# A change to a kernel

A Trainium2 kernel in raw Bass. Each change is traced through the code before it is run; then its result is given, and at the end why.

## The inputs

From the reference program:

~~~python
kernel_name = 'mk_adj_preln_d1_adj_r2_b2a7dd'
_drawn_inputs = setup_inputs
def setup_inputs(seed: int=0):
    np.random.seed(seed)
    _w = jnp.asarray
    def _rec_inputs():
        import jax
        import jax.numpy as jnp
        _gk = jax.random.key(seed)
        x = 7.22e-05 + 1 * jax.random.normal(jax.random.fold_in(_gk, 1), (4096, 512), jnp.float32)
        _a = jax.random.bernoulli(jax.random.fold_in(_gk, 2), 0.00195312, (4096, 4096))
        _a = jnp.logical_or(_a, jnp.swapaxes(_a, -1, -2))
        _a = jnp.logical_or(_a, jnp.eye(4096, dtype=bool))
        _af = _a.astype(jnp.float32)
        adj = _af
        return (x, adj)
    x, adj = _rec_inputs()
    def _L0_gnn_setup():
        import jax, jax.numpy as jnp
        import numpy as np
        N = 4096
        D = 512
        key = jax.random.key(seed)
        ks = jax.random.split(key, 13)
        w_scale = 1.0 / np.sqrt(D)
        inp = {'query': jax.random.normal(ks[0], (N, D), dtype=jnp.float32), 'key': jax.random.normal(ks[1], (N, D), dtype=jnp.float32), 'value': jax.random.normal(ks[2], (N, D), dtype=jnp.float32), 'adj_matrix': jax.random.randint(ks[3], (N, N), 0, 2).astype(jnp.float32), 'Wq': jax.random.normal(ks[4], (D, D), dtype=jnp.float32) * w_scale, 'bq': jax.random.normal(ks[5], (D,), dtype=jnp.float32) * 0.01, 'Wk': jax.random.normal(ks[6], (D, D), dtype=jnp.float32) * w_scale, 'bk': jax.random.normal(ks[7], (D,), dtype=jnp.float32) * 0.01, 'Wv': jax.random.normal(ks[8], (D, D), dtype=jnp.float32) * w_scale, 'bv': jax.random.normal(ks[9], (D,), dtype=jnp.float32) * 0.01, 'Wm': jax.random.normal(ks[10], (D, D), dtype=jnp.float32) * w_scale, 'bm': jax.random.normal(ks[11], (D,), dtype=jnp.float32) * 0.01}
        return inp
    _L0_gnn_all = _L0_gnn_setup()
    _L0_gnn_in = {k: v for k, v in _L0_gnn_all.items() if k in ('key', 'value', 'Wq', 'bq', 'Wk', 'bk', 'Wv', 'bv', 'Wm', 'bm')}
    del _L0_gnn_all
    return {'x': x, 'adj': adj, 'L0_gnn_key': _L0_gnn_in['key'], 'L0_gnn_value': _L0_gnn_in['value'], 'L0_gnn_Wq': _L0_gnn_in['Wq'], 'L0_gnn_bq': _L0_gnn_in['bq'], 'L0_gnn_Wk': _L0_gnn_in['Wk'], 'L0_gnn_bk': _L0_gnn_in['bk'], 'L0_gnn_Wv': _L0_gnn_in['Wv'], 'L0_gnn_bv': _L0_gnn_in['bv'], 'L0_gnn_Wm': _L0_gnn_in['Wm'], 'L0_gnn_bm': _L0_gnn_in['bm']}
def setup_inputs(seed=0):
    import zlib
    import numpy as np
    out = dict(_drawn_inputs(seed))
    spreads = {}
    factors = {'L0_gnn_bq': 64.0, 'L0_gnn_bk': 64.0, 'L0_gnn_bv': 6.089, 'L0_gnn_bm': 5.69}
    for name, (base, spread) in spreads.items():
        noise = np.random.default_rng([zlib.crc32(name.encode()), seed]).standard_normal(out[name].shape)
        drawn = base * np.exp(spread * noise) if base else spread * noise
        out[name] = jnp.asarray(drawn.astype(out[name].dtype))
    for name, factor in factors.items():
        out[name] = (out[name] * factor).astype(out[name].dtype)
    return out
~~~

## The kernel

This version passes the check below. Parts that the changes do not touch are left out, as marked.

~~~python
import concourse.bass as bass
from concourse import mybir
from contextlib import ExitStack
def adjacency_attention(nc, x, adj, key, value, Wq, bq, Wk, bk, Wv, bv, Wm, bm, out):
    fp32 = mybir.dt.float32
    fp16 = mybir.dt.float16
    bf16 = mybir.dt.bfloat16
    i32 = mybir.dt.int32
    ALU = mybir.AluOpType
    ACT = mybir.ActivationFunctionType
    X = mybir.AxisListType.X
    ABSMAX = bass.bass_isa.ReduceOp.absmax
# ... lines 13 to 18 left out
    NC = M // CW
    NB = N // P
    STEPS = NB * NC
    PASS = 2 * NC
    NPASS = STEPS // PASS
    LAG_P = 9
# ... lines 25 to 35 left out
    with ctx:
        def sb(name, shape, dt=fp32):
            return ctx.enter_context(nc.sbuf_tensor(name, shape, dt))
        def sem(name):
            return ctx.enter_context(nc.semaphore(name))
# ... lines 41 to 44 left out
        A_sb = sb("A_sb", [P, 2, ND, D], fp16)
        B_sb = sb("B_sb", [P, 2, ND, D], fp16)
        xq = sb("xq", [P, D])
        ho = sb("ho", [P, 2, ND, P], fp16)
        osb = sb("osb", [P, D])
        xr = sb("xr", [P, D])
        qT = sb("qT", [P, 2, 2, ND, P], fp16)
        pT = sb("pT", [P, 2, 2, CM, P], fp16)
        ph = sb("ph", [P, 2, CW], fp16)
        row = sb("row", [P, 2, D], fp16)
# ... lines 55 to 62 left out
        tb = early[:, :].bitcast(fp16).rearrange("p (h n) -> p h n", h=2)
# ... lines 64 to 70 left out
        UNITS = [(5, 4), (7, 6)]
        FACTORS = [(w, f) for w in range(len(UNITS)) for f in ("B11", "B21", "B22", "T1", "T2", "T3", "T4")]
        kt = nc.dram_tensor("key_factors", [len(FACTORS), P, 4 * CW], fp16, kind="Internal")
# ... lines 74 to 84 left out
        S = [bank("S0"), bank("S1")]
# ... lines 86 to 105 left out
        RING = [W[0], O[0], O[1], M0]
        ROUND = {0: [W[0], O[0], O[1], S[0]], 1: [W[0], O[0], O[1], S[0]], 2: [W[0], O[0], O[1], S[1]]}
        B_BANKS = [M1, W[0], O[1], M0]
        def bank_of(n):
            if FILLS[n] == "B":
                return B_BANKS[n - FILLS.index("B")]
            return ROUND.get(n // ND, RING)[n % ND]
        def pair_of_banks(n):
            h = 1 if FILLS[n] == "B" else n % ND // 2
            return R[:, 2 * h:2 * h + 2, :].rearrange("p b n -> p (b n)")
        def last_in_bank(n):
            return max((k for k in range(n) if bank_of(k) is bank_of(n)), default=None)
        def read_by_act(n):
            return FILLS[n] == "Wm^T"
        def reads(n, by_act):
            return sum(read_by_act(k) == by_act for k in range(n + 1))
        def last_fill(what):
            return max(n for n, f in enumerate(FILLS) if f == what)
        V_SQUARES = [0, 0, 0, 1, 2, 3, 4, 6, 10]
        V_TILES = [0] * 10 + [4 * n for n in range(1, 9)]
        def v_tiles(s, half):
            if not (isinstance(s.t, int) and s.t < len(V_TILES) - 1):
                return range(0)
            a, b = V_TILES[s.t], V_TILES[s.t + 1]
            middle = (a + b + 1) // 2
            return range(a, middle) if half == 0 else range(middle, b)
        HS = 512.0
        def k_stage(g):
            return Kbuf[:, g * 2048:(g + 1) * 2048].rearrange("p (j d) -> p j d", j=CM)
        def k_pair(g, half, s, n=1):
            at = (g * 2 + half) * ND * CW + s * CW
            return Kbuf[:, :].bitcast(fp16)[:, at:at + n * CW]
        V_PARTS = [(g * CM, CM) for g in range(NC - 1)] + [(M // P - 4, 2), (M // P - 2, 1), (M // P - 1, 1)]
        WM_STEP, SUM_STEP, BIAS_STEP, B_STEPS, B_OUT = 6, 7, 10, {7: 0, 8: 1, 9: 2, 10: 3}, (10, 11)
        VB_LARGEST, VB_SCALES = 8, 9
        V_LOADS = [(2,), (3,), (4, 5), (6, 7, 8, 9)]
        def v_stage(j, n=1):
            if j >= M // P - 2:
                return (xr, osb)[j - (M // P - 2)][:, :]
            return Vbuf[:, (j + 2) * D:(j + 2 + n) * D]
        def v_pair(j, half):
            at = (2 * j + half) * D
            return Vbuf[:, :].bitcast(fp16)[:, at:at + D]
        FIRST_ORDER, SECOND_ORDER = [0, 1, 2, 3, 5, 4, 7, 6], [4, 0, 5, 1, 6, 2, 7, 3]
        SECOND_PROBS = [4, 5, 6, 7, 0, 1, 2, 3]
        UNIT, NU, MAKE_STEP, FIRST = 4, len(UNITS), 19, 4
        RING_Q, MIX_Q = (4, 5, 6), 7
        def group_at(i, j):
            if isinstance(i, int) and i + j // PASS <= 0:
                return j % NC
            return (FIRST_ORDER if j % PASS < NC else SECOND_ORDER)[j % NC]
        def probs_group_at(i, j):
            return group_at(i, j) if isinstance(i, int) and i + j // PASS <= 0 or j % PASS < NC else SECOND_PROBS[j % NC]
        def tile_of(i, j):
            return z_slot(j // NC % 2, group_at(i, j))
        def probs_of(i, u):
            return z_slot(u // NC % 2, probs_group_at(i, u))
        def ring(q, h, s):
            at = UNIT * 2 * ND * CW + (q * 4 + h * 2 + s) * CW
            return Kbuf[:, :].bitcast(fp16)[:, at:at + CW]
        def ring_slot(q):
            at = UNIT * 2 * ND * CW + q * 4 * CW
            return Kbuf[:, :].bitcast(fp16)[:, at:at + 4 * CW]
        def z_slot(p, g):
            return Zbuf[:, p, g * CW:(g + 1) * CW]
        SUM_U, SUM_W = [z_slot(1, one) for one, _ in UNITS], [z_slot(1, two) for _, two in UNITS]
        FULLS = [z_slot(0, 4), z_slot(0, 5)]
        mixes = Zbuf[:, 0, (NC - 2) * CW:NC * CW]
        qS = ring_slot(MIX_Q).rearrange("p (h s n) -> p h s n", h=2, s=2 * ND)
        XF = W[0]
        CHAIN = {"T1": 3, "T2": 2, "T4": 2, "T3": 3}
        PIECES = [(w, t, s) for w in range(NU) for s in range(2) for t in CHAIN]
        HEAD = {1: (1, 2, 3, 4, 4, 5), 2: (8, 9, 10, 11, 11, 12), 3: (14, 15, 16, 17, 17, 18),
                4: (21, 22, 23, 24, 24, 25), 5: (29, 30, 31, 32, 32, 33), 6: (37, 38, 39, 40, None, 41)}
        def chain_before(m):
            return sum(CHAIN[t] for _, t, _ in PIECES[:m])
        def top_bank(what):
            return {"A": W[1], "VB": O[0]}.get(what, M1)
        def blk(ap, s):
            return ap[:, s * P:(s + 1) * P]
        w_in = [sem(f"w_in{k}") for k in range(ND)]
        m_in, wv_in, bm_in = sem("m_in"), sem("wv_in"), sem("bm_in")
        b_in = sem("b_in")
        k_in = [sem(f"k_in{g}") for g in range(NC)]
        v_in = [sem(f"v_in{g}") for g in range(len(V_PARTS))]
        x_in = sem("x_in")
        x2_in = sem("x2_in")
        adj_in = [sem(f"adj_in{s}") for s in range(ADJ_SLOTS)]
        stored = sem("stored")
        ident_ready = sem("ident_ready")
        bcol_mm, bcol, bdot_ready, w_part = sem("bcol_mm"), sem("bcol"), sem("bdot_ready"), sem("w_part")
# ... lines 197 to 207 left out
        ones_ready = sem("ones_ready")
        k_sum = sem("k_sum")
        k_sum2 = sem("k_sum2")
        dot_done, mix_ready, units_ready, first_units = sem("dot_done"), sem("mix_ready"), sem("units_ready"), sem("first_units")
        k_small = sem("k_small")
        v_small = sem("v_small")
        v_sum = sem("v_sum")
        ounit_ready = sem("ounit_ready")
        v_hi = sem("v_hi")
        v_ready = sem("v_ready")
        v_scaled = sem("v_scaled")
        v_ready2 = sem("v_ready2")
        bn_ready = sem("bn_ready")
        stats_ready = sem("stats_ready")
        var_ready = sem("var_ready")
        root_ready = sem("root_ready")
        rstd_ready = sem("rstd_ready")
        h_hi = sem("h_hi")
        h_split, h_in = sem("h_split"), sem("h_in")
        o_hi, o_split, o_in = sem("o_hi"), sem("o_split"), sem("o_in")
        q_split, q_in = sem("q_split"), sem("q_in")
        xn_ready, xs_ready = sem("xn_ready"), sem("xs_ready")
        xT_done = sem("xT_done")
        hT_ready = sem("hT_ready")
        qp_done = sem("qp_done")
        q_small = sem("q_small")
        q_scaled = sem("q_scaled")
        qTp_done = sem("qTp_done")
        q_hi = sem("q_hi")
        q_ready = sem("q_ready")
        scores_done = sem("scores_done")
        z1_ready = sem("z1_ready")
        abs_ready = sem("abs_ready")
        drop_ready = sem("drop_ready")
        cmax_ready = sem("cmax_ready")
        rowmax_ready = sem("rowmax_ready")
        smax_ready = sem("smax_ready")
        exp_done = sem("exp_done")
        pT_in = [sem(f"pT_in{s}") for s in range(2)]
        pT_spare = [sem(f"pT_spare{s}") for s in range(2)]
        last_row, last_T, last_hi, last_lo = sem("last_row"), sem("last_T"), sem("last_hi"), sem("last_lo")
        p_hi = sem("p_hi")
        p_lo = sem("p_lo")
        pv_done = sem("pv_done")
        split_seen, slot_seen = sem("split_seen"), sem("slot_seen")
        rsum_ready = sem("rsum_ready")
        outp_done = sem("outp_done")
        xr_ready = sem("xr_ready")
        res_ready = sem("res_ready")
        kb_stored, kt_stored = sem("kb_stored"), sem("kt_stored")
        kept_in, kr_in = sem("kept_in"), {q: sem(f"kr_in{q}") for q in RING_Q}
        x_step, kt_hi, kt_lo = sem("x_step"), sem("kt_hi"), sem("kt_lo")
        s_steps, s_made, s_hi, s_ready = sem("s_steps"), sem("s_made"), sem("s_hi"), sem("s_ready")
        unit_mm, p1_ready, mixed, y_ready = sem("unit_mm"), sem("p1_ready"), sem("mixed"), sem("y_ready")
        Q_SMALL = 5
        TOPS = {"A": 1, "K0": 2, "K1": 3, "K2": 4, "K3": 5, "VB": 6}
        KPAIRS = {"K0": (0, 1), "K1": (1, 2), "K2": (2, 3), "K3": (3, 4)}
        def wait(eng, s, v):
            if not (isinstance(v, int) and v <= 0):
                eng.wait_ge(s, v)
        class Step:
            def __init__(self, i, j):
                self.t, self.j, self.c, self.p = PASS * i + j, j, j % NC, (j // NC) % 2
                self.b = 2 * i + j // NC
                fixed = isinstance(i, int)
                t, b = (self.t, self.b) if fixed else (PASS + j, 2 + j // NC)
                late = fixed and i > 0
                self.has_scores = not late or t < STEPS
                self.has_max = t >= 1 and (not late or t - 1 < STEPS)
                self.has_P = t >= LAG_P and (not late or t - LAG_P < STEPS)
                self.has_V = t >= LAG_V and (not late or t - LAG_V < STEPS)
                self.i = i
                def row_at(stage, steady):
                    if fixed and self.t < 42:
                        found = [n + 1 for n in HEAD if HEAD[n][stage] == self.t]
                        return found[0] if found else None
                    if not steady:
                        return None
                    n = self.b + (3 if self.c >= 5 else 2)
                    return n if not late or n <= NB else None
                self.stats = row_at(0, self.c == 5)
                self.halves_h = row_at(1, self.c == 6)
                self.turned = row_at(2, self.c == 7)
                self.projected = row_at(3, self.c == 7)
                self.scaled = row_at(4, j in (0, NC + 4))
                self.halves_q = row_at(5, j in (0, NC + 1))
                self.has_next = not late or b + 1 < NB
                self.has_exp = b >= 1 and (not late or b - 1 < NB)
                self.has_out = b >= 2 and (not late or b - 2 < NB)
                self.more_adj = not late or t + ADJ_SLOTS < STEPS
                self.more_x = self.halves_q is not None and (not late or self.halves_q < NB)
                self.pair = NPAIR * 2 * i + (j - LAG_P) // 2
                self.p_turn = PASS // 2 * i + (j - LAG_P + 1) // 2
                self.p_before = PASS // 2 * i + (j - LAG_P) // 2
                self.v_turn = PASS // 2 * i + (j - LAG_V) // 2
                self.g = group_at(i, j)
                self.in_slot = NC * (j // NC) + (self.g if fixed and i == 1 else (FIRST_ORDER, SECOND_PROBS)[j // NC].index(self.g))
                self.strassen = self.has_scores and (not fixed or i >= FIRST - 1)
                self.unit, self.w = None, 0
                if self.strassen and UNIT <= j < NC:
                    self.w, self.unit = (j - UNIT) // 2, (j - UNIT) % 2
                elif self.strassen and j >= NC and j % 2 == 0:
                    self.w, self.unit = (j - NC) // 4, 2 + (j - NC) // 2 % 2
                self.nth = i - (FIRST - 1)
                self.prefetch = self.strassen and (not fixed or i < NPASS - 1)
                self.making = self.t - MAKE_STEP if fixed and MAKE_STEP - 1 <= self.t < MAKE_STEP + 2 * len(PIECES) else None
                self.adj_n = (PASS // ADJ_SLOTS) * i + j // ADJ_SLOTS
        def by_pool(j):
            return j % 4 == 3 and j > 3
        def in_pairs(eng, j):
            n = sum(by_pool(k) == by_pool(j) for k in range(j + 1))
            eng.wait_ge(v_ready2 if by_pool(j) else v_ready, n)
        LAST = LAG_V + 5
        SECOND_ROW = 9
        def second(s):
            u = s.j - LAG_P
            return u % 2 == 1 and not (isinstance(s.t, int) and s.t - LAG_P < SECOND_ROW)
        def spare(u):
            return isinstance(u, int) and u >= STEPS - NC and u // 2 % 2 == 0
        def spares(u):
            return sum(spare(k) for k in range(u % 2, u, 2)) if isinstance(u, int) else 0
        def slot_of(u, turn):
            if spare(u):
                return adjb[:, turn, :].bitcast(fp16).rearrange("p (h m n) -> p h m n", h=2, m=CM)
            return pT[:, turn, :, :, :]
        def landed(eng, u, turn, before):
            if spare(u):
                wait(eng, pT_spare[turn], 16 * (spares(u) + before))
            else:
                wait(eng, pT_in[turn], 16 * (u // 2 - spares(u) + before))
        def last_out(s):
            return isinstance(s.t, int) and s.b - 2 == NB - 1
        def rows_p(s):
            if spare(s.t - LAG_P):
                return qT[:, (s.j - LAG_P) % 2, :, :, :].rearrange("p h s n -> p h (s n)")
            return osb[:, :].bitcast(fp16).rearrange("p (h n) -> p h n", h=2) if second(s) else ph[:, :, :]
        def run(engine, step):
            for i in range(FIRST):
                for j in range(PASS):
                    step(Step(i, j))
            with engine.Fori(FIRST, NPASS - 1) as i:
                for j in range(PASS):
                    step(Step(i, j))
            for j in range(PASS):
                step(Step(NPASS - 1, j))
            for j in range(LAST):
                step(Step(NPASS, j))
        block = ctx.enter_context(nc.Block())
        @block.sync
        def _(sp):
            def load_adj(b, c, slot):
                sp.dma_start(adjb[:, slot, :], adj[bass.ds(b * P, P), c * CW:(c + 1) * CW])\
                    .then_inc(adj_in[slot], 16)
            kv = key.rearrange("(g j p) d -> g p j d", p=P, j=CM)
            vv = value.rearrange("(j p) d -> p j d", p=P)
            wqv, wkv = [w.rearrange("(p k) d -> p k d", k=ND) for w in (Wq, Wk)]
            for k in range(ND):
                sp.dma_start(Wq_sb[:, k, :], wqv[:, k, :]).then_inc(w_in[k], 16)
                sp.dma_start(Wk_sb[:, k, :], wkv[:, k, :]).then_inc(w_in[k], 16)
            sp.dma_start(xq[:, :], x[0:P, :]).then_inc(x_in, 16)
            for g in range(NC):
                if g == ADJ_TURN:
                    for t in range(ADJ_SLOTS):
                        load_adj(0, t, t)
                sp.dma_start(k_stage(g), kv[g, :, :, :]).then_inc(k_in[g], 16)
            def load_factor(what, q):
                sp.dma_start(ring_slot(q), kt[FACTORS.index(what), :, :]).then_inc(kr_in[q] if q in kr_in else kept_in, 16)
            def h_T(s):
                wait(sp, h_split, s.turned - 1)
                sp.sem_inc(split_seen, 1)
                wait(sp, outp_done, s.turned - 4)
                sp.sem_inc(slot_seen, 1)
                sp.dma_start_transpose(ho[:, :, :, :].rearrange("p h s n -> p (h s) n"), row[:, :, :].rearrange("p h d -> p (h d)"))\
                    .then_inc(h_in, 16)
            def load_values(parts):
                for g in parts:
                    j, m = V_PARTS[g]
                    sp.dma_start(v_stage(j, m).rearrange("p (j d) -> p j d", j=m), vv[:, j:j + m, :]).then_inc(v_in[g], 16)
            sp.dma_start(Wm_sb, Wm.rearrange("(k p) d -> p k d", p=P)).then_inc(m_in, 16)
            sp.dma_start(Wv_sb, Wv.rearrange("(p k) d -> p k d", k=ND)).then_inc(wv_in, 16)
            load_values([0, 1])
            sp.wait_ge(dot_done, 1)
            sp.dma_start(xq[:, :], x[P:2 * P, :]).then_inc(x_in, 16)
            sp.dma_start(obias[:, :], bm.partition_broadcast(P)).then_inc(bm_in, 16)
            def step(s):
                rows = row[:, :, :].rearrange("p h d -> p (h d)")
                if s.turned is not None and not (isinstance(s.t, int) and s.t < PASS):
                    h_T(s)
                if s.strassen and s.j == 5:
                    wait(sp, scores_done, s.t)
                    load_factor((1, "B21"), 4)
                if s.strassen and s.j == 6:
                    wait(sp, unit_mm, 6 * s.nth + 3)
                    load_factor((1, "T1"), 5)
                    wait(sp, scores_done, s.t)
                    load_factor((1, "B22"), 6)
                if s.strassen and s.j == 7:
                    sp.wait_ge(kt_stored, 16 * 2 * len(PIECES))
                    wait(sp, scores_done, s.t)
                    load_factor((0, "T3"), 4)
                if s.strassen and s.j == 8:
                    wait(sp, scores_done, s.t)
                    load_factor((1, "T3"), 6)
                if s.strassen and s.j == 9:
                    wait(sp, scores_done, s.t)
                    load_factor((1, "T4"), 4)
                if s.has_scores and s.more_adj:
                    wait(sp, z1_ready, s.t + 1)
                    sp.sem_inc(slot_seen, 1)
                    load_adj(s.b + (s.c + ADJ_SLOTS) // NC, group_at(s.i, s.j + ADJ_SLOTS), s.j % ADJ_SLOTS)
                if s.turned is not None and isinstance(s.t, int) and s.t < PASS:
                    h_T(s)
                if s.has_P:
                    u = s.j - LAG_P
                    wait(sp, p_lo, s.t - LAG_P + 1)
                    sp.sem_inc(split_seen, 1)
                    turn = s.t - LAG_P
                    if not isinstance(s.t, int) or turn < STEPS - NC:
                        wait(sp, pv_done, s.t - LAG_P - 1)
                    elif turn >= STEPS - NC + 2:
                        wait(sp, pv_done, turn - 3)
                    sp.sem_inc(slot_seen, 1)
                    sp.dma_start_transpose(slot_of(turn, u % 2).rearrange("p h m n -> p (h m) n"),
                                           rows_p(s).rearrange("p h n -> p (h n)"))\
                        .then_inc(pT_spare[u % 2] if spare(turn) else pT_in[u % 2], 16)
                if s.making is not None:
                    if s.making >= 0:
                        (w, t, part), half = PIECES[s.making // 2], s.making % 2
                        dst = kt[FACTORS.index((w, t)), :, :].rearrange("p (h s n) -> p h s n", h=2, s=2)
                        sp.wait_ge(kt_lo, s.making + 1)
                        sp.dma_start(dst[:, :, part, half * 256:(half + 1) * 256], tb[:, :, :]).then_inc(kt_stored, 16)
                if s.c == 4 and s.has_out and not last_out(s):
                    wait(sp, o_split, s.b - 1)
                    sp.sem_inc(split_seen, 1)
                    if s.has_next:
                        wait(sp, qp_done, s.b + 2)
                        sp.sem_inc(slot_seen, 1)
                    sp.dma_start_transpose(ho[:, :, :, :].rearrange("p h s n -> p (h s) n"), rows).then_inc(o_in, 16)
                if s.halves_q is not None:
                    wait(sp, q_split, s.halves_q - 1)
                    sp.sem_inc(split_seen, 1)
                    wait(sp, scores_done, NC * (s.halves_q - 2))
                    sp.sem_inc(slot_seen, 1)
                    sp.dma_start_transpose(qT[:, 1 - s.p, :, :, :].rearrange("p h s n -> p (h s) n"), rows).then_inc(q_in, 16)
                    if s.more_x:
                        sp.dma_start(xq[:, :], x[bass.ds(s.halves_q * P, P), :]).then_inc(x_in, 16)
                first_out = isinstance(s.t, int) and s.b == 2
                if s.c == first_out and s.has_out:
                    o = s.b - 2
                    if first_out:
                        in_pairs(sp, M // P - 2)
                    wait(sp, stored, 16 * o)
                    sp.dma_start(xr[:, :], x[bass.ds(o * P, P), :]).then_inc(x2_in, 16)
                if isinstance(s.t, int) and s.t < len(V_LOADS):
                    load_values(V_LOADS[s.t])
                if s.making is not None:
                    if s.making in (1, 3, 5, 7, 9, 11):
                        w, k = divmod(s.making // 2, 3)
                        factor, g, at = (("B11", UNITS[w][0], 0), ("B21", UNITS[w][0], 2), ("B22", UNITS[w][1], 2))[k]
                        raw = Kbuf[:, :].bitcast(fp16)[:, g * 2 * ND * CW:(g + 1) * 2 * ND * CW]\
                            .rearrange("p (h n) -> p h n", h=2)[:, :, at * CW:(at + 2) * CW]
                        sp.dma_start(kt[FACTORS.index((w, factor)), :, :].rearrange("p (h n) -> p h n", h=2), raw).then_inc(kb_stored, 16)
                kept = [(0, "B11"), (0, "T2"), (1, "B11"), (1, "T2")]
                if isinstance(s.t, int) and s.t in (43, 44, 45, 48):
                    k = (43, 44, 45, 48).index(s.t)
                    if k == 0:
                        sp.wait_ge(kb_stored, 16 * 3 * NU)
                        sp.wait_ge(x_step, chain_before(8))
                        sp.wait_ge(scores_done, 43)
                    sp.wait_ge(kt_stored, 16 * (28 if k == 3 else 16))
# ... lines 478 to 501 left out
        def _(pool):
# ... lines 503 to 565 left out
            def row_mixes(i):
                nth = i - (FIRST - 1)
                wait(pool, q_in, 16 * (2 * i + 1))
                wait(pool, p_lo, PASS * (i - 1) + NC)
# ... lines 570 to 581 left out
            def step(s):
# ... lines 583 to 615 left out
                if isinstance(s.t, int) and s.t == STEPS - PASS:
# ... lines 617 to 625 left out
        def _(pe):
# ... lines 627 to 667 left out
            def bank_of_next():
# ... lines 669 to 672 left out
                elif bank_of(fill) is S[1]:
# ... lines 674 to 772 left out
            def step(s):
                if s.has_scores:
# ... lines 775 to 786 left out
                    elif s.unit == 0:
# ... lines 788 to 793 left out
                    elif s.unit == 1:
# ... lines 795 to 797 left out
                    elif s.unit == 2:
# ... lines 799 to 832 left out
                if s.has_V:
                    jw = s.j - LAG_V
                    if isinstance(s.t, int) and s.t - LAG_V >= STEPS - NC:
                        landed(pe, s.t - LAG_V, jw % 2, 1)
                    else:
                        wait(pe, pT_in[jw % 2], 16 * (s.v_turn + 1))
                    if jw % NC == 0:
                        wait(pe, o_split, s.b - 2)
                        if isinstance(s.t, int) and s.t < LAG_V + PASS:
# ... lines 842 to 847 left out
                    for m in range(CM):
                        if s.unit == 0 and m == 1:
                            wait(pe, kr_in[4], 64 * s.nth + 16 * (s.w + 1))
                            wait(pe, p1_ready, NU * s.nth + s.w + 1)
                            unit_product(S[s.j % 2], qT[:, 0, :, 2:4, :], 4, False).then_inc(scores_done, 1)
                        if s.unit == 1 and m == CM - 1:
                            wait(pe, mixed, 2 * NU * s.nth + 2 * s.w + 2)
# ... lines 855 to 857 left out
                        last = split_product(O[(jw // NC) % 2][:, :], [slot_of(s.t - LAG_V, jw % 2)[:, h, m, :] for h in range(2)],
                                             [v_pair(tile, h) for h in range(2)],
                                             jw % NC == 0 and m == 0, jw % NC == NC - 1 and m == CM - 1)
                    last.then_inc(pv_done, 1)
                if s.projected is not None:
                    if isinstance(s.t, int) and s.t < NC:
                        pe.wait_ge(k_small, 4 * NPAIR)
                    elif isinstance(s.t, int) and s.t < PASS:
# ... lines 866 to 894 left out
        def _(act):
# ... lines 896 to 951 left out
            square_key(1, 1)
            square_key(2, 2)
            h_T(1, 0)
            act.wait_ge(a_small, 4)
            for s in range(ND):
                high_of(A_sb[:, 0, s, :], ast[:, 4:5])
            act.wait_ge(aside_mm, 1)
            nc.scalar.activation(qbias[:, :], S[1][:, :], ACT.Copy).then_inc(aside_read, 1)
            act.wait_ge(aside_mm, 2)
            nc.scalar.activation(qk, once, ACT.Copy).then_inc(aside_read, 1)
            square_key(3, 3)
            key_high(0)
            square_key(4, 4)
            q_high(1, 0)
            square_key(5, 5)
            key_high(1)
            def square_value(g):
                j, m = V_PARTS[g]
                act.wait_ge(v_in[g], 16)
                if g > 0:
                    act.wait_ge(v_sum, g)
                else:
                    act.wait_ge(aside_mm, 3)
                scrap = pT[:, :, :, :, :].rearrange("p a b m n -> p (a b m n)").bitcast(bf16)[:, 0:m * D]
                nc.scalar.activation(scrap, v_stage(j, m), ACT.Square, accum_out=vsum[:, g:g + 1]).then_inc(v_sum, 1)
            def value_high(j):
                if j == 0:
                    act.wait_ge(v_small, 4)
                if j >= 2:
                    in_pairs(act, j - 2)
                if by_pool(j):
                    act.wait_ge(v_scaled, sum(by_pool(k) for k in range(j + 1)))
                    nc.scalar.activation(v_pair(j, 0), v_stage(j), ACT.Copy).then_inc(v_hi, 1)
                else:
                    nc.scalar.activation(v_pair(j, 0), v_stage(j), ACT.Copy, scale=v_scale).then_inc(v_hi, 1)
            def step(s):
                if s.unit == 0:
                    wait(act, unit_mm, 6 * s.nth + 3 * s.w + 1)
                    wait(act, p_lo, PASS * (s.i - 1) + NC + 2 * s.w + 2)
                    nc.scalar.activation(SUM_U[s.w], S[s.j % 2][:, :], ACT.Copy).then_inc(p1_ready, 1)
                if s.has_P:
                    u = s.j - LAG_P
                    if u % 2 == 0:
                        wait(act, exp_done, s.pair + 1)
                    if isinstance(s.t, int) and s.t - LAG_P < SECOND_ROW:
                        wait(act, pT_in[1 - u % 2], 16 * s.p_turn)
                    elif isinstance(s.t, int) and s.t - LAG_P >= STEPS - NC:
                        landed(act, s.t - LAG_P, u % 2, 0)
                    else:
                        wait(act, pT_in[u % 2], 16 * s.p_before)
                    if isinstance(s.t, int) and s.t - LAG_P == SECOND_ROW:
                        in_pairs(act, M // P - 1)
                    nc.scalar.activation(rows_p(s)[:, 0, :], probs_of(s.i, u), ACT.Copy, scale=PSCALE).then_inc(p_hi, 1)
                if s.making is not None and s.making >= 0:
                    half = s.making % 2
                    act.wait_ge(x_step, chain_before(s.making // 2 + 1))
                    wait(act, kt_stored, 16 * s.making)
                    nc.scalar.activation(tb[:, 0, :], XF[:, half * 256:(half + 1) * 256], ACT.Copy).then_inc(kt_hi, 1)
                if isinstance(s.t, int):
                    if s.t == WM_STEP:
                        weights_transposed()
                    if s.t < NC - FIRST_KEYS:
                        key_high(s.t + FIRST_KEYS)
                    if s.t == B_OUT[0]:
                        high_b(True)
                    if s.t == B_OUT[1]:
                        high_b(False)
                for j in v_tiles(s, 0):
                    value_high(j)
                if s.has_scores:
                    wait(act, z1_ready, s.t + 1)
                    wait(act, cmax_ready, s.t)
                    nc.scalar.activation(drop[:, :], tile_of(s.i, s.j), ACT.Abs).then_inc(abs_ready, 1)
                if s.c % 2 == 0 and s.has_exp:
                    k, pp = probs_group_at(s.i, s.j - NC) // 2, 1 - s.p
                    if s.c == 0:
                        wait(act, smax_ready, 2 * s.b)
                    at = Zbuf[:, pp, 2 * k * CW:2 * (k + 1) * CW]
                    nc.scalar.activation(at, at, ACT.Exp, bias=smx[:, pp, 2 * NPAIR + 1:2 * NPAIR + 2], scale=smx[:, pp, NPAIR + k:NPAIR + k + 1],
                                         accum_out=psums[:, pp, k:k + 1]).then_inc(exp_done, 1)
                if s.strassen and s.j == 2:
                    act.wait_ge(x_step, chain_before(len(PIECES)))
                    wait(act, scores_done, PASS * s.i)
                    wait(act, s_made, s.nth + 1)
                    nc.scalar.activation(qS[:, 0, :, :].rearrange("p s n -> p (s n)"), mixes, ACT.Copy).then_inc(s_hi, 1)
                for j in v_tiles(s, 1):
                    value_high(j)
                if s.halves_h is not None:
                    wait(act, xn_ready, s.halves_h)
                    wait(act, rstd_ready, s.halves_h)
                    wait(act, q_in, 16 * (s.halves_h - 2))
                    wait(act, o_in, 16 * (s.halves_h - 4))
                    nc.scalar.activation(row[:, 0, :], xq[:, :], ACT.Copy, scale=rstd[:, 2:3]).then_inc(h_hi, 1)
                if s.c == 3 and s.has_out and last_out(s):
                    act.wait_ge(outp_done, NB - 1)
                    for h in range(2):
                        act.wait_ge(last_T, h + 1)
                        nc.scalar.activation(ho[:, 0, 2 * h:2 * h + 2, :].rearrange("p s n -> p (s n)"), (M0, W[0])[h][:, 0:256],
                                             ACT.Copy).then_inc(last_hi, 1)
                if s.c == 3 and s.has_out and not last_out(s):
                    wait(act, rsum_ready, 3 * (s.b - 1))
                    wait(act, pv_done, NC * (s.b - 1))
                    wait(act, q_in, 16 * (s.b + 1) if s.has_next else 16 * (NB - 1))
                    nc.scalar.activation(row[:, 0, :], O[s.p][:, :], ACT.Copy, scale=rsum[:, 2:3]).then_inc(o_hi, 1)
                if s.halves_q is not None:
                    wait(act, q_scaled, s.halves_q)
                    wait(act, h_in, 16 * (s.halves_q - 1))
                    nc.scalar.activation(row[:, 0, :], xq[:, :], ACT.Copy).then_inc(q_hi, 1)
                if isinstance(s.t, int):
                    if s.t in (0, 1):
                        square_key(s.t + 6, s.t + 6)
                    if s.t < len(V_SQUARES) - 1:
                        for g in range(V_SQUARES[s.t], V_SQUARES[s.t + 1]):
                            square_value(g)
            run(act, step)
        @block.vector
        def _(dve):
            def row_stats(n):
                wait(dve, x_in, 16 * n)
                nc.vector.bn_stats(bn[:, :], xq[:, :]).then_inc(bn_ready, 1)
            def mean_var():
                nc.vector.bn_aggr(mv[:, :], bn[:, :]).then_inc(stats_ready, 1)
            def normalise(n):
                wait(dve, stats_ready, n)
                nc.vector.tensor_scalar(xq[:, :], xq[:, :], mv[:, 0:1], 0.0, ALU.subtract, ALU.max).then_inc(xn_ready, 1)
            def row_dot(n, qst=qst):
                nc.vector.tensor_tensor_reduce(out=xq[:, :], in0=xq[:, :], in1=wrow[:, :], scale=1.0, scalar=0.0, op0=ALU.mult,
                                               op1=ALU.add, accum_out=qst[:, 4:5]).then_inc(dot_done, 1)
            def row_scales(n, q, qst=qst):
                first = Q_SMALL * (n - 1)
# ... lines 1082 to 1258 left out
            def make_factor(m):
                w, t, f = PIECES[m]
                b11, b12, b21, b22 = [[k_pair(g, h, f + at) for h in range(2)] for at in (0, 2) for g in UNITS[w]]
# ... lines 1262 to 1275 left out
                    last = tile_of(s.i, s.j - 1)
                    nc.vector.tensor_tensor_reduce(out=last, in0=drop[:, :], in1=last, scale=1.0, scalar=-3.4e38,
                                                   op0=ALU.add, op1=ALU.max, accum_out=cmx[:, q, c:c + 1])\
                        .then_inc(cmax_ready, 1)
                    if s.c == 0:
                        wait(dve, cmax_ready, s.t)
                        nc.vector.tensor_reduce(smx[:, q, 0:NPAIR], cmx[:, q, :].rearrange("p (a b) -> p a b", b=2), X, ALU.max)\
                            .then_inc(rowmax_ready, 1)
                        wait(dve, exp_done, NPAIR * (s.b - 2))
                        nc.vector.tensor_copy(smx[:, q, NPAIR:2 * NPAIR], unit[:, q, :]).then_inc(smax_ready, 1)
                        wait(dve, rowmax_ready, 3 * s.b - 2)
                        nc.vector.tensor_tensor(smx[:, q, 0:NPAIR], smx[:, q, 0:NPAIR], unit[:, q, :], ALU.mult).then_inc(rowmax_ready, 1)
                        wait(dve, rowmax_ready, 3 * s.b - 1)
                        nc.vector.tensor_reduce(smx[:, q, 2 * NPAIR:2 * NPAIR + 1], smx[:, q, 0:NPAIR], X, ALU.max).then_inc(rowmax_ready, 1)
                        wait(dve, rowmax_ready, 3 * s.b)
                        nc.vector.tensor_scalar(smx[:, q, 2 * NPAIR + 1:2 * NPAIR + 2], smx[:, q, 2 * NPAIR:2 * NPAIR + 1], -1.0, None,
                                                ALU.mult).then_inc(smax_ready, 1)
            def step(s):
                r = s.p
                z = tile_of(s.i, s.j)
                if s.unit == 0:
                    wait(dve, p1_ready, NU * s.nth + s.w + 1)
                    wait(dve, unit_mm, 6 * s.nth + 3 * s.w + 2)
                    nc.vector.tensor_tensor(SUM_U[s.w], W[0][:, :], SUM_U[s.w], ALU.add).then_inc(mixed, 1)
                if s.unit == 1:
                    wait(dve, unit_mm, 6 * s.nth + 3 * s.w + 3)
                    wait(dve, drop_ready, s.t)
                    wait(dve, p_lo, PASS * (s.i - 1) + NC + 2 * s.w + 1)
                    wait(dve, mixed, 2 * NU * s.nth + 2 * s.w + 1)
                    nc.vector.tensor_tensor(SUM_W[s.w], S[s.j % 2][:, :], SUM_U[s.w], ALU.add).then_inc(mixed, 1)
                    tile_max(s)
                if s.has_scores:
                    if isinstance(s.t, int) and s.t < NC:
                        dve.wait_ge(first_units, 2 * (s.c // 2 + 1))
                    elif s.c == 0:
                        wait(dve, units_ready, 2 * s.b)
                    if isinstance(s.t, int) and NC <= s.t < NC + ND:
                        dve.wait_ge(wv_seen, 1)
                        dve.wait_ge(b_round, s.t - NC + 1)
                    if isinstance(s.t, int) and s.t == NC + NC // 2:
                        dve.wait_ge(o_sum, 1)
                    wait(dve, scores_done, s.t + 1)
                    wait(dve, adj_in[s.j % ADJ_SLOTS], 16 * (s.adj_n + 1))
                    wait(dve, p_lo, s.t - PASS - s.j + s.in_slot + 1)
                    wait(dve, drop_ready, s.t)
                    shift = rs[:, r, 3, s.g // 2:s.g // 2 + 1]
                    if not s.unit:
                        nc.vector.scalar_tensor_tensor(out=z, in0=S[s.j % 2][:, :], scalar=shift,
                                                       in1=adjb[:, s.j % ADJ_SLOTS, :], op0=ALU.add, op1=ALU.mult)\
                            .then_inc(z1_ready, 1)
                    else:
                        late = (W[0], S[0])[s.w]
                        bank, other = ((S[s.j % 2], SUM_U[s.w]), (late, SUM_W[s.w]), (late, SUM_U[s.w]))[s.unit - 1]
                        wait(dve, mixed, 2 * NU * s.nth + 2 * s.w + 2)
                        nc.vector.scalar_tensor_tensor(out=z, in0=bank[:, :], scalar=shift, in1=other,
                                                       op0=ALU.add, op1=ALU.add).then_inc(y_ready, 1)
                        wait(dve, y_ready, 3 * NU * s.nth + (s.w + 1 if s.unit == 1 else NU * (1 + s.w) + s.unit - 1))
                        nc.vector.tensor_tensor(z, z, adjb[:, s.j % ADJ_SLOTS, :], ALU.mult).then_inc(z1_ready, 1)
                if s.unit != 1:
                    tile_max(s)
                if isinstance(s.t, int):
                    if s.t == 0:
                        widest("K2", 1).then_inc(wide_done, 1)
                    if s.t == 1:
                        key_scales("K2")
                    if s.t == 3:
                        key_scales("K3")
                    if s.t == VB_LARGEST:
                        dve.wait_ge(v_sum, len(V_PARTS))
                        nc.vector.tensor_reduce(wmax[:, 4:5], vsum[:, :], X, ALU.max).then_inc(part_max, 1)
                if s.stats is not None:
                    row_stats(s.stats)
                if s.has_P:
                    u = s.j - LAG_P
                    wait(dve, p_hi, s.t - LAG_P + 1)
                    nc.vector.scalar_tensor_tensor(out=rows_p(s)[:, 1, :], in0=probs_of(s.i, u), scalar=PSCALE,
                                                   in1=rows_p(s)[:, 0, :], op0=ALU.mult, op1=ALU.subtract).then_inc(p_lo, 1)
                if s.strassen and s.j == 3:
                    wait(dve, s_hi, s.nth + 1)
                    nc.vector.tensor_tensor(qS[:, 1, :, :].rearrange("p s n -> p (s n)"), mixes,
                                            qS[:, 0, :, :].rearrange("p s n -> p (s n)"), ALU.subtract).then_inc(s_ready, 1)
                if s.making is not None and s.making >= 0:
                    dve.wait_ge(kt_hi, s.making + 1)
                    half = s.making % 2
                    nc.vector.tensor_tensor(tb[:, 1, :], XF[:, half * 256:(half + 1) * 256], tb[:, 0, :], ALU.subtract).then_inc(kt_lo, 1)
                if isinstance(s.t, int) and s.t < NC - FIRST_KEYS:
                    key_low(s.t + FIRST_KEYS)
                if isinstance(s.t, int):
# ... lines 1364 to 1404 left out
                if s.c == 3 and s.has_out:
# ... lines 1406 to 1412 left out
                    if last_out(s):
                        dve.wait_ge(rsum_ready, 3 * NB)
                        dve.wait_ge(pv_done, STEPS)
# ... lines 1416 to 1478 left out
~~~

## The check

Each version is built for the chip and then run in the instruction-level simulator with its race detector on. The run must end, and the outputs must be finite and agree with the reference within bounds. A version can fail by a data race, a semaphore race, a deadlock, NaN or inf, wrong values, a read of memory that it has not written, or a refusal by the build. The simulator fills memory that was never written with NaN and refuses most reads of bytes that still belong to an earlier tile.

## Change 1, to the kernel above

~~~diff
--- before.py
+++ after.py
@@ -249,6 +249,7 @@
         p_hi = sem("p_hi")
         p_lo = sem("p_lo")
         pv_done = sem("pv_done")
+        lo_seen, turn_seen = sem("lo_seen"), sem("turn_seen")
         split_seen, slot_seen = sem("split_seen"), sem("slot_seen")
         rsum_ready = sem("rsum_ready")
         outp_done = sem("outp_done")
@@ -417,19 +418,6 @@
                     load_adj(s.b + (s.c + ADJ_SLOTS) // NC, group_at(s.i, s.j + ADJ_SLOTS), s.j % ADJ_SLOTS)
                 if s.turned is not None and isinstance(s.t, int) and s.t < PASS:
                     h_T(s)
-                if s.has_P:
-                    u = s.j - LAG_P
-                    wait(sp, p_lo, s.t - LAG_P + 1)
-                    sp.sem_inc(split_seen, 1)
-                    turn = s.t - LAG_P
-                    if not isinstance(s.t, int) or turn < STEPS - NC:
-                        wait(sp, pv_done, s.t - LAG_P - 1)
-                    elif turn >= STEPS - NC + 2:
-                        wait(sp, pv_done, turn - 3)
-                    sp.sem_inc(slot_seen, 1)
-                    sp.dma_start_transpose(slot_of(turn, u % 2).rearrange("p h m n -> p (h m) n"),
-                                           rows_p(s).rearrange("p h n -> p (h n)"))\
-                        .then_inc(pT_spare[u % 2] if spare(turn) else pT_in[u % 2], 16)
                 if s.making is not None:
                     if s.making >= 0:
                         (w, t, part), half = PIECES[s.making // 2], s.making % 2
@@ -1034,6 +1022,19 @@
                     wait(act, scores_done, PASS * s.i)
                     wait(act, s_made, s.nth + 1)
                     nc.scalar.activation(qS[:, 0, :, :].rearrange("p s n -> p (s n)"), mixes, ACT.Copy).then_inc(s_hi, 1)
+                if s.has_P:
+                    u = s.j - LAG_P
+                    wait(act, p_lo, s.t - LAG_P + 1)
+                    act.sem_inc(lo_seen, 1)
+                    turn = s.t - LAG_P
+                    if not isinstance(s.t, int) or turn < STEPS - NC:
+                        wait(act, pv_done, s.t - LAG_P - 1)
+                    elif turn >= STEPS - NC + 2:
+                        wait(act, pv_done, turn - 3)
+                    act.sem_inc(turn_seen, 1)
+                    act.dma_start_transpose(slot_of(turn, u % 2).rearrange("p h m n -> p (h m) n"),
+                                           rows_p(s).rearrange("p h n -> p (h n)"))\
+                        .then_inc(pT_spare[u % 2] if spare(turn) else pT_in[u % 2], 16)
                 for j in v_tiles(s, 1):
                     value_high(j)
                 if s.halves_h is not None:
~~~

### Trace

1. The diff, hunk by hunk.
 - Hunk 1 adds two semaphores, `lo_seen` and `turn_seen`.
 - Hunk 2 removes from the SP step the `has_P` block: the `p_lo` wait, the `pv_done` wait, one increment each of `split_seen` and `slot_seen`, and the transpose of `rows_p(s)` into `slot_of(turn, u % 2)` that signals `pT_in` or `pT_spare`.
 - Hunk 3 puts the same block into the ACT step, after the `qS` copy and before `v_tiles(s, 1)`, with the new semaphores in place of the old two.

2. New names. Both semaphores are created beside the others, and only ACT increments them. No printed line waits on them, nor on `split_seen` or `slot_seen`, whose totals shrink. Keeping separate names means that SP and ACT never increment one semaphore. The `pT_in` and `pT_spare` increments now come only from the ACT queue's DMAs, since the SP copies are gone.

3. Legality. The Trainium skill's DMA page gives the plain transpose to HWDGE, issued from SP or ACT, with a 2-byte dtype and an SBUF destination. The data is fp16; the destination is `pT` or the fp16 view of `adjb`. In the `Fori` body `s.t` is symbolic, so `spare(turn)` is False and the `pv_done` branch with a register value is taken. ACT already waits on such values, for example `wait(act, z1_ready, s.t + 1)`.

4. Can the transpose read a half-written row? ACT writes `rows_p(s)[:, 0, :]` and signals `p_hi`; DVE waits `p_hi` at `s.t - LAG_P + 1`, writes half 1 and signals `p_lo`. The moved `wait(act, p_lo, s.t - LAG_P + 1)` precedes the issue. At t = 9 it asks for 1, at t = 20 for 12. Both halves are complete, with no reliance on ACT queue order.

5. Can ACT overwrite a row still being read? For u < 9 there is one buffer `ph`, and ACT waits `pT_in[1 - u % 2]` for `16 * s.p_turn`. At u = 1, t = 10, `p_turn` is 1, so `pT_in[0]` must reach 16, which is transpose 0. At u = 2 it is `pT_in[1]` at 16. Later, with two buffers, u = 10 asks `pT_in[0]` for 80, the five even transposes 0 to 8. DVE's half-1 write follows through `p_hi`. These waits sit on transposes ACT issued in earlier steps, so they do not wait on themselves.

6. Destination reuse. In the steady case `pv_done` must reach u - 1, so PV of u - 2 has read the slot. In the tail, turns STEPS-8 and STEPS-7 go to `adjb`; turn STEPS-6 waits STEPS-9, finishing PV of STEPS-10, the last user of `pT` slot 0; turn STEPS-4 waits STEPS-7, finishing STEPS-8 in the spare. The `p_lo` of turn STEPS-8 comes at t = STEPS+1, after every `z1` read of `adjb`. The early scrap use of `pT` by `square_value` is finished too: DVE waits `v_sum` for all parts at t = 8, before the first `p_lo`.

7. Does the `p_lo` wait close a cycle? ACT in step t signals `p_hi`, then runs the abs of tile t, then waits `p_lo`. DVE in step t runs `z1`, `tile_max` (which uses the abs of tile t-1), `row_stats`, then the low half. Nothing in that printed path needs ACT work placed after the moved block. In step 9, tiles 2 and 3 come from `v_tiles(s, 1)` after the block; DVE's printed step has no value-low work before its `p_lo`.

8. Does the `pv_done` wait close a cycle? `LAG_V` is left out. `V_TILES` finishes the four tiles of turn u at step u + 9, and `LAST = LAG_V + 5` would equal PASS = 16 for 11, so 11 is the fitting value but not a printed one. With 11, ACT in step t waits for PV of t - 11, which PE runs in that step. At t = 11 it is PV 0, using V tiles 0 to 3 from step 9. In Strassen steps PE also waits `p1_ready` and `mixed`: `p1_ready` is ACT's first work in the step, and `mixed` is DVE's first work, needing `p1_ready`, `unit_mm` and `drop_ready` for tile t-1. All lie ahead of the block. With 12, PE's unit-0 wait on ACT's next step would close a cycle; the printed tables speak against 12.

9. What does SP lose? It no longer has the order that `p_lo` and `pv_done` gave.
 - `load_adj` has its `z1_ready` wait; the `xr` load has `in_pairs` the first time and `stored` later; the `xq` load has `q_split`.
 - `qT` writes have `scores_done`; factor loads have `scores_done` or `unit_mm`; `tb` stores have `kt_lo`.
 - `ho` for an output has `qp_done` while `has_next` holds. Later, at b = NB-1, the q transpose's `q_split` and the `z1_ready` waits put the last query projection in the past. At b = NB the `o_split` chain remains, and the DVE lines that would carry `outp_done` into it are partly left out.

10. Two transposing streams. SP still issues transposes for `h_in`, `o_in` and `q_in`, and ACT now issues the probabilities. Are they serialised? At c = 7 `h_T` waits `h_split` and `outp_done`, neither of which waits for `pT_in` at the count of ACT's newest transpose, so an ACT transpose can be in flight. The skill's DMA page says that two such streams silently corrupt both outputs on the chip. That is a real hazard of the silicon. The byte ranges (`ho`, `qT`, `pT`) are however disjoint, so it is not a race over one address; nothing printed says whether the simulator carries the crossbar fault.

11. Semaphore reuse. Two transposes on `pT_in[k]` are u and u + 2; the second is issued after PV of u, which waited for the first's full 16. Counts therefore cannot be met by a mixture. The spares behave alike through `turn - 3`.

12. Weighing. Every byte and semaphore dependence followed is closed, and the wait graph has no cycle with the lag that the tables indicate. The riskiest new access is ACT's transpose into a `pT` slot, closed by `wait(act, pv_done, s.t - LAG_P - 1)`. The remaining risks are the unserialised transposes across two queues, which could surface as a race or wrong values, and a stall of ACT if the lag differs. A pass is the likelier forecast.

Verdict before the run: it passes the check (chance of passing: 62 in 100).

### Result

The version failed with a data race.

~~~text
RaceCondition: Serialization hazard (transpose DMA then transpose DMA): the earlier instruction completes at semaphore $204 >= 16 and engine SP has only waited for $204 >= 0 when the current instruction issues; two descriptor streams (different issuing engines or SWDGE queues) may have crossbar transposes in flight at the same time. On trn2 both complete with status ok while whole source rows can land in the wrong columns of both destinations. Make that engine wait for the value the earlier instruction completes at, its full completion count: a smaller count, or waiting only until the earlier instruction has issued, is not enough.
Earlier instruction:
I-4752 : ACT DmaTransposeAnt out=[dt.float16@pT_set:[[2048, 128], [128, 8], [1, 128]]] in=[dt.float16@ph_set:[[1024, 128], [1, 1024]]] tile_src_rows=16 tile_src_cols=128  update:S[pT_in0]+=16
Current instruction:
I-131 :  SP DmaTransposeAnt out=[dt.float16@ho_set:[[1024, 128], [128, 8], [1, 128]]] in=[dt.float16@row_set:[[1024, 128], [1, 1024]]] tile_src_rows=16 tile_src_cols=128  update:S[h_in]+=16
~~~

## Trying a fix

Step 10 found it: ACT's transpose I-4752, `ph` into `pT`, completes at $204 (`pT_in0`) >= 16; SP issues I-131, `row` into `ho`, having waited only for 0. Moving the three remaining SP transposes to ACT supplies one stream without cross-queue counts.

~~~diff
--- before.py
+++ after.py
@@ -379,6 +379,4 @@
                 wait(sp, outp_done, s.turned - 4)
                 sp.sem_inc(slot_seen, 1)
-                sp.dma_start_transpose(ho[:, :, :, :].rearrange("p h s n -> p (h s) n"), row[:, :, :].rearrange("p h d -> p (h d)"))\
-                    .then_inc(h_in, 16)
             def load_values(parts):
                 for g in parts:
@@ -431,5 +429,4 @@
                         wait(sp, qp_done, s.b + 2)
                         sp.sem_inc(slot_seen, 1)
-                    sp.dma_start_transpose(ho[:, :, :, :].rearrange("p h s n -> p (h s) n"), rows).then_inc(o_in, 16)
                 if s.halves_q is not None:
                     wait(sp, q_split, s.halves_q - 1)
@@ -437,5 +434,4 @@
                     wait(sp, scores_done, NC * (s.halves_q - 2))
                     sp.sem_inc(slot_seen, 1)
-                    sp.dma_start_transpose(qT[:, 1 - s.p, :, :, :].rearrange("p h s n -> p (h s) n"), rows).then_inc(q_in, 16)
                     if s.more_x:
                         sp.dma_start(xq[:, :], x[bass.ds(s.halves_q * P, P), :]).then_inc(x_in, 16)
@@ -1023,4 +1019,11 @@
                     wait(act, s_made, s.nth + 1)
                     nc.scalar.activation(qS[:, 0, :, :].rearrange("p s n -> p (s n)"), mixes, ACT.Copy).then_inc(s_hi, 1)
+                rows = row[:, :, :].rearrange("p h d -> p (h d)")
+                if s.turned is not None:
+                    wait(act, h_split, s.turned - 1)
+                    act.sem_inc(lo_seen, 1)
+                    wait(act, outp_done, s.turned - 4)
+                    act.sem_inc(turn_seen, 1)
+                    act.dma_start_transpose(ho[:, :, :, :].rearrange("p h s n -> p (h s) n"), rows).then_inc(h_in, 16)
                 if s.has_P:
                     u = s.j - LAG_P
@@ -1036,4 +1039,11 @@
                                            rows_p(s).rearrange("p h n -> p (h n)"))\
                         .then_inc(pT_spare[u % 2] if spare(turn) else pT_in[u % 2], 16)
+                if s.c == 4 and s.has_out and not last_out(s):
+                    wait(act, o_split, s.b - 1)
+                    act.sem_inc(lo_seen, 1)
+                    if s.has_next:
+                        wait(act, qp_done, s.b + 2)
+                        act.sem_inc(turn_seen, 1)
+                    act.dma_start_transpose(ho[:, :, :, :].rearrange("p h s n -> p (h s) n"), rows).then_inc(o_in, 16)
                 for j in v_tiles(s, 1):
                     value_high(j)
@@ -1059,4 +1069,9 @@
                     wait(act, h_in, 16 * (s.halves_q - 1))
                     nc.scalar.activation(row[:, 0, :], xq[:, :], ACT.Copy).then_inc(q_hi, 1)
+                    wait(act, q_split, s.halves_q - 1)
+                    act.sem_inc(lo_seen, 1)
+                    wait(act, scores_done, NC * (s.halves_q - 2))
+                    act.sem_inc(turn_seen, 1)
+                    act.dma_start_transpose(qT[:, 1 - s.p, :, :, :].rearrange("p h s n -> p (h s) n"), rows).then_inc(q_in, 16)
                 if isinstance(s.t, int):
                     if s.t in (0, 1):
~~~

All four printed transpose sites now issue from ACT, so no two streams meet. Each moved DMA takes its split and slot waits along; SP keeps its own waits for the loads behind them, including `q_split` before `xq` is reloaded. The new risks are a cycle through ACT's `q_split` or `pv_done` wait, since `LAG_V` and DVE's split lines are left out, and an unprinted SP transpose. A pass is likelier than not. Chance of passing: 72 in 100.

The patched version passed the check.

The run confirms that issuing the three other printed transposes from ACT clears the hazard, and that the moved waits close no cycle; it was not run on a chip. This cures the fault. It gives up SP's separate issue of those copies: ACT now stalls on `h_split`, `o_split` and `q_split`. That SP's kept `outp_done` and `qp_done` waits serve later loads is a guess at left-out lines; no run removed them.

## Why change 1 failed

The Trainium skill's DMA page decides the case: the transposes issued from SP and those issued from ACT are two crossbar streams, and the later stream must wait for the earlier one's full completion count. Before the change every printed transpose was on SP, so there was one stream and no such wait was needed. A chip is exposed too: by the skill, whole source rows can land in wrong columns with status ok.

The trace in hindsight. Step 10 reached the hazard, said that neither `h_split` nor `outp_done` waits for `pT_in` at the count of ACT's newest transpose, and then set it aside because the "byte ranges (`ho`, `qT`, `pT`) are however disjoint". The rule is about streams in flight, not addresses. Step 12 then ranked this below the closed byte dependences.

Step 10 also tested only the steady case, "at c = 7". By `HEAD[2]`, `s.turned` is 3 at t = 10, where c is 2, one step after ACT's first transpose. At t = 9 ACT issues that transpose, then writes `row` and signals `h_hi`. A wait on `h_split` can thus follow the issue, but it does not show completion.

Step 3 accepted ACT as a legal issuer, which is right for a single copy, but did not ask which transposes stayed on SP. The row, slot and semaphore counts of steps 5, 6 and 11 hold on recount. Step 8's lag stays an inference, though the patched version, which keeps the moved `pv_done` wait on ACT, ran to its end.

To carry over. When a change moves some DMA transposes to another issuing engine, list every transpose, or gather with transpose, left on the other streams, and look for a wait on the earlier transpose's full completion count before each transpose that can follow one of another stream, not just before a stream's first. Disjoint buffers do not close that question.
